# A change to a kernel

A Trainium2 kernel in raw Bass. Each change is traced through the code before it is run; then its result is given, and at the end why.

## The inputs

From the reference program:

~~~python
kernel_name = 'mk_perceiver_d2_seqx_r4_082b63'
~~~

The reference program's inputs, by name, type and shape:

~~~text
x: float32 [8, 64, 512]
ctx_2048: float32 [8, 1601, 512]
itok_BxS_0_1023: int32 [8, 64]
L0_xattn_W_kvc: float32 [512, 128]
L0_xattn_W_dq: float32 [512, 192]
L0_xattn_W_uq: float32 [192, 2048]
L0_xattn_W_qr: float32 [192, 1024]
L0_xattn_W_uk: float32 [128, 2048]
L0_xattn_W_kr: float32 [128, 64]
L0_xattn_W_uv: float32 [128, 2048]
L0_xattn_W_o: float32 [2048, 512]
L0_attn_Wq: float32 [512, 2048]
L0_attn_Wk: float32 [512, 2048]
L0_attn_Wv: float32 [512, 2048]
L0_attn_Wo: float32 [2048, 512]
L0_attn_lambda_init: float32 [16]
L0_ffn_w_gate_up: float32 [4096, 512]
L0_ffn_w_proj: float32 [512, 2048]
L1_xattn_decay: float32 []
L1_xattn_W_in: float32 [512, 512]
L1_xattn_b_in: float32 [512]
L1_xattn_W_out: float32 [512, 512]
L1_xattn_b_out: float32 [512]
L1_xattn_gamma: float32 [512]
L1_xattn_beta: float32 [512]
L1_attn_w_q: float32 [512, 512]
L1_attn_w_k: float32 [128, 512]
L1_attn_w_v: float32 [128, 512]
L1_attn_w_o: float32 [512, 512]
L1_attn_q_gain: float32 [16]
L1_ffn_SU_ug: float32 [512]
L1_ffn_SU_dp: float32 [2048]
L1_ffn_Wscale_ug: float32 [4096]
L1_ffn_Wscale_dp: float32 [512]
L1_ffn_W_up: float32 [2048, 512]
L1_ffn_W_gate: float32 [2048, 512]
L1_ffn_W_down: float32 [512, 2048]
~~~

## The kernel

This version passes the check below. Parts that the changes do not touch are left out, as marked.

~~~python
from contextlib import ExitStack
import numpy as np
import concourse.bass as bass
from concourse import mybir
F32 = mybir.dt.float32
F32R = mybir.dt.float32r
BF16 = mybir.dt.bfloat16
F16 = mybir.dt.float16
I32 = mybir.dt.int32
ALU = mybir.AluOpType
ACT = mybir.ActivationFunctionType
AX = mybir.AxisListType
P = 128
B, S, D = 8, 64, 512
N = B * S
# ... lines 16 to 23 left out
PAIRS = H // 2
# ... lines 25 to 37 left out
    def wait(self, back=0):
# ... lines 39 to 89 left out
        self.bank = ctx.enter_context(nc.psum_tensor("banks", [P, 8, 512], F32))
# ... lines 91 to 97 left out
        self.ln_tr, self.ln_hi, self.ln_lo = self.sem("ln_tr"), self.sem("ln_hi"), self.sem("ln_lo")
# ... lines 99 to 124 left out
    def __init__(self, core, scope, name, transposed=True, dt=F32R, xn=None):
# ... lines 126 to 131 left out
    def __init__(self, core, to, transposed=True, x=None, banks=2):
        self.to, self.x, self.banks = to, core.x if x is None else x, banks
# ... lines 134 to 138 left out
    def vector(self, dve, ch, ahead=None):
# ... lines 140 to 144 left out
    def vector_rest(self, dve, ch, ahead=None):
# ... lines 146 to 182 left out
    def tensor(self, pe):
        c, nc, u = self.c, self.c.nc, self.u
        for m in range(M):
            pe.wait_ge(c.ln_xn, M * u + m + 1)
            if m >= self.banks:
                pe.wait_ge(c.ln_lo, M * self.t + m - self.banks + 1)
            for k in range(C):
                ins = nc.tensor.transpose(c.bank[:, m % self.banks, k * P:(k + 1) * P], self.to.xn[:, m, k * P:(k + 1) * P],
                                          c.ident[:, :])
            ins.then_inc(c.ln_tr, 1)
# ... lines 193 to 241 left out
    def gpsimd(self, pool):
        nc = self.c.nc
        nc.gpsimd.memset(self.ones8[:, :], 1.0).then_inc(self.memsets, 1)
        nc.gpsimd.memset(self.col[:, :, 1], 1.0 / T).then_inc(self.memsets, 1)
        nc.gpsimd.memset(self.col[:, :, 2:32], 0.0).then_inc(self.memsets, 1)
# ... lines 247 to 393 left out
    def gpsimd(self, pool, h):
        c = self.c
        if h == 0:
            pool.wait_ge(self.in_, 32)
        for m in (2 * h, 2 * h + 1):
            pool.wait_ge(self.y_ok, m + 1)
            c.nc.gpsimd.tensor_tensor(c.x[:, m, :], c.x[:, m, :], self.gb[1], ALU.add).then_inc(self.x_beta, 1)
# ... lines 401 to 428 left out
class WindowAttention:
    G, TG = N // 8, 8
# ... lines 431 to 439 left out
    def __init__(self, core, scope, ctxsum):
# ... lines 441 to 462 left out
        self.seg8 = small("seg8", [8, self.G], I32)
        self.seg8f = small("seg8f", [8, 2, self.G], F32)
        self.rep = small("rep", [8, P], F32)
        self.g = small("g", [P, 6, self.G], F32)
        self.jrow = small("jrow", [P, WIN], F32)
        self.vb = small("vb", [P, self.G, WIN], F32)
# ... lines 469 to 473 left out
        with ExitStack() as one:
# ... lines 475 to 479 left out
            self.vt = a("vt", [P, self.G, WIN], F32)
# ... lines 481 to 520 left out
        self.o_out, self.oh_, self.ol_, self.v_done, self.v_hi, self.v_lo = (
            sem("o_out"), sem("oh_"), sem("ol_"), sem("v_done"), sem("v_hi"), sem("v_lo"))
# ... lines 523 to 547 left out
    def sync(self, sp):
# ... lines 549 to 560 left out
        def load(i):
            c.fill(sp, 0, f[0] + 2 + i, [(c.raw[0][:, 0:3 * HD], d["L0_xattn_W_uq"][i, :, :])])
            src = d["L0_xattn_W_qr"][:, i * 2 * ROPE:(i + 1) * 2 * ROPE]
            c.fill(sp, 1, f[1] + 1 + i, [(c.raw[1][:, 0:2 * ROPE], src[0:P, :]), (c.raw[1][:, 2 * ROPE:4 * ROPE], src[QC - P:QC, :])])
            c.fill(sp, 2, f[2] + 2 + i, [(c.raw[2][:, 0:2 * LAT], d["L0_xattn_W_uk"][i, :, :])])
        sp.dma_start(self.segb[:, :], d["itok"].unsqueeze(0).broadcast_to([P, N])).then_inc(self.cs_in, 16)
        load(0)
# ... lines 568 to 577 left out
        for i in range(PAIRS):
            if i < PAIRS - 1:
                load(i + 1)
# ... lines 581 to 671 left out
    def scalar(self, act):
# ... lines 673 to 742 left out
        R = self.G // 4
# ... lines 744 to 766 left out
        act.wait_ge(self.o_out, R)
# ... lines 768 to 806 left out
    def group_masks(self, dve, ch):
# ... lines 808 to 810 left out
        v.tensor_copy(g[:, 0, :], self.c.bank[:, 7, 0:self.G]).then_inc(self.g_out, 1)
# ... lines 812 to 824 left out
    def key_masks(self, dve, ch):
        v, g = self.c.nc.vector, self.g
        wide = lambda a: a.unsqueeze(2).broadcast_to([P, self.G, WIN])
        j = self.jrow[:, :].unsqueeze(1).broadcast_to([P, self.G, WIN])
# ... lines 829 to 848 left out
    def vector(self, dve, ch, following):
# ... lines 850 to 918 left out
        R = self.G // 4
# ... lines 920 to 922 left out
        for r in range(R + 2):
# ... lines 924 to 944 left out
            if r >= 2:
# ... lines 946 to 949 left out
                    at = slice(a * (N // 2) + 16 * (r - 2), a * (N // 2) + 16 * (r - 2) + 16)
                    ins = v.scalar_tensor_tensor(self.qa[:, at, :], self.inv[:, at].unsqueeze(2).broadcast_to([P, 16, H]), self.cm[:, b + a:b + a + 1],
                                                 c.bank[:, 6 + r % 2, a * 2 * P:(a + 1) * 2 * P].rearrange("p (t h) -> p t h", h=H), ALU.mult, ALU.add)
                ins.then_inc(self.o_out, 1)
            if r < R:
                dve.wait_ge(self.e_done, r + 1)
                ch(v.tensor_reduce(mx[:, 1, :], s[:, :, :], AX.X, ALU.add))
                ch.wait()
                ch(v.reciprocal(mx[:, 2, :], mx[:, 1, :]))
                ch.wait()
                ch(v.tensor_tensor(mx[:, 2, :], mx[:, 2, :], self.g[:, 5, g4], ALU.mult))
                ch.wait()
                v.tensor_tensor(s[:, :, :], s[:, :, :], mx[:, 2, :].unsqueeze(2).broadcast_to([P, 4, self.KEYS]), ALU.mult).then_inc(self.p_done, 1)
        def low(i, k):
            for h in range(2):
                dve.wait_ge(self.oh_, 4 * i + 2 * k + h + 1)
                v.tensor_tensor(self.on[k][1][h][:, :], self.qa[:, :, i * 4 + k * 2 + h], self.on[k][0][h][:, :].bitcast(F32), ALU.subtract).then_inc(self.ol_, 1)
        low(0, 0)
        def outputs(i, k, n):
            if n < PAIRS - 1:
                low(i + k, 1 - k)
            for h in range(2):
                dve.wait_ge(self.v_hi, 4 * i + 2 * k + h + 1)
                v.tensor_tensor(self.vo[k][1][h][:, :], c.bank[:, 2 * k + h, :], self.vo[k][0][h][:, :].bitcast(F32), ALU.subtract).then_inc(self.v_lo, 1)
        self.output_rounds(dve, outputs)
        for m in range(M):
            dve.wait_ge(self.y_done, PAIRS + m)
            v.tensor_tensor(c.x[:, m, :], c.x[:, m, :], c.bank[:, 4 + m, :], ALU.add).then_inc(self.y_add, 1)
            dve.wait_ge(self.y_add, m + 1)
            following.vector_stats(ch, m)
    def tensor(self, pe):
        c, nc = self.c, self.c.nc
        f, K8 = self.f, self.KEYS
        self.ln.tensor(pe)
        pe.wait_ge(c.ln_lo, M * self.ln.t + M)
        pe.wait_ge(c.split_lo[2], f[2] + 1)
        for n in range(2):
            cols = lambda t: t[:, n * P:n * P + P]
            w = [t[:, 0:C * 2 * P].rearrange("p (c n) -> p c n", c=C) for t in (c.wh[2], c.wl[2])]
            for j in range(C):
                ins = mm3(nc, c.bank[:, 2 + n, :], (cols(w[0][:, j, :]), cols(w[1][:, j, :])), (self.to.xTh[:, j, :], self.to.xTl[:, j, :]), j == 0, j == C - 1)
            ins.then_inc(self.qc_done, 1)
        def turn(u, js):
            m, j0 = u // 3, 3 * (u % 3)
            if u % 3 == 0 and js[0] == 0:
                pe.wait_ge((self.win_in0, self.win_in1)[m % 2], 16 * (m // 2 + 1))
            for j in js:
                n = 3 * u + j
                if n in (3, 4):
                    pe.wait_ge(self.qc_lo, n - 2)
                if n >= 5:
                    pe.wait_ge(self.t_lo, n - 4)
                for k in range(C):
                    ins = nc.tensor.transpose(c.bank[:, self.TURN_BANKS[n % 5], k * P:(k + 1) * P], self.win[m % 2][:, j0 + j, k * P:(k + 1) * P], c.ident[:, :])
            if js[-1] == 2:
                ins.then_inc(self.t_done, 1)
        def compress(u):
            pe.wait_ge(self.t_lo, 3 * u + 3)
            if u:
                pe.wait_ge(self.kst_out, u)
            w = [t[:, 0:C * LAT].rearrange("p (c n) -> p c n", c=C) for t in (c.wh[0], c.wl[0])]
# ... lines 1011 to 1032 left out
        for u in range(self.UNITS):
# ... lines 1034 to 1044 left out
            if u == 1:
                pe.wait_ge(self.seg_f, 1)
                nc.tensor.matmul(c.bank[:, 7, 0:self.G], self.rep[:, :], self.seg8f[:, 1, :], start=True, stop=True).then_inc(self.g_done, 1)
# ... lines 1048 to 1098 left out
        R = self.G // 4
# ... lines 1100 to 1115 left out
        for r in range(R + 2):
# ... lines 1117 to 1123 left out
            if r < R:
                if r:
                    pe.wait_ge(self.s_read, r)
                for e in range(2):
                    groups = [a * (self.G // 2) + 2 * r + e for a in range(2)]
# ... lines 1129 to 1139 left out
                for q in range(4):
                    g = q // 2 * (self.G // 2) + 2 * r + q % 2
# ... lines 1142 to 1146 left out
                self.cs.tensor_chunk(pe, 2, 2, 3)
                self.cs.tensor_tail(pe, 2, 3)
            if r in self.TURN:
                pe.wait_ge(self.cm_out, self.TURN[r] // 2 * 2)
                self.cs.tensor_turn(pe, self.TURN[r], 5)
            if r == 1:
                self.cs.tensor_chunk(pe, 3, 0, 3)
                self.cs.tensor_chunk(pe, 3, 1, 3)
            if r >= 2:
                pe.wait_ge(self.pt_out, r - 1)
                pe.wait_ge(self.cn_out, r - 1)
                if r >= 4:
                    pe.wait_ge(self.o_out, r - 3)
                for q in range(4):
                    ins = nc.tensor.matmul(c.bank[:, 6 + r % 2, q * P:(q + 1) * P], self.cn[(r - 2) % 3][:, q, :], self.pt[r % 2][:, q, :], start=True, stop=True)
                ins.then_inc(self.o_done, 1)
        def values(i, k, n):
            slot, fill = self.slot_v(k, i)
            pe.wait_ge(c.split_lo[slot], fill)
            for h in range(2):
                pe.wait_ge(self.ol_, 4 * i + 2 * k + h + 1)
                if n >= 2:
                    pe.wait_ge(self.v_lo, 4 * i + 2 * k - 2)
                cols = slice(h * HD, (h + 1) * HD)
                mm3(nc, c.bank[:, 2 * k + h, :], (c.wh[slot][:, cols], c.wl[slot][:, cols]), tuple(part[h][:, :] for part in self.on[k]), True, True).then_inc(self.v_done, 1)
        def outputs(i, k, n):
            if n < PAIRS - 1:
                values(i + k, 1 - k, n + 1)
            slot, fill = self.slot_y(k, i)
            pe.wait_ge(c.split_lo[slot], fill)
            pe.wait_ge(self.v_lo, 4 * i + 2 * k + 2)
            for m in range(M):
                for h in range(2):
                    ins = mm3(nc, c.bank[:, 4 + m, :], tuple(part[h][:, m * P:(m + 1) * P] for part in self.vo[k]),
                              tuple(t[:, h * D:(h + 1) * D] for t in (c.wh[slot], c.wl[slot])), n == 0 and h == 0, n == PAIRS - 1 and h == 1)
                if n == PAIRS - 1 or m == M - 1:
                    ins.then_inc(self.y_done, 1)
        pe.wait_ge(self.o_out, R)
        values(0, 0, 0)
        self.output_rounds(pe, outputs)
class DiffAttention:
    def __init__(self, core, scope, ternary):
        self.c, self.tw = core, ternary
        nc = core.nc
        sb = lambda name, shape, dt: scope.enter_context(nc.sbuf_tensor(name, shape, dt))
        self.to = Normed(core, scope, "da")
        self.ln = LayerNorm(core, self.to, banks=4)
        self.q = sb("da_q", [P, 2, N], F32)
        self.k = sb("da_k", [P, 2, N], F32)
        self.v = sb("da_v", [P, M, 2 * HD], F32)
        self.s = [sb(f"da_s{h}", [P, 8, S], F32) for h in range(2)]
        self.mx = [sb(f"da_max{h}", [P, 8], F32) for h in range(2)]
        self.r = [sb(f"da_r{h}", [P, 2, 8], F32) for h in range(2)]
        self.a = [sb(f"da_a{h}", [P, M, P], F32) for h in range(2)]
        self.at = [sb(f"da_at{h}", [P, M, P], F32) for h in range(2)]
        self.oh = [sb(f"da_oh{h}", [P, N], F32R) for h in range(2)]
        self.ol = [sb(f"da_ol{h}", [P, N], F32R) for h in range(2)]
        self.mask = sb("da_mask", [P, M, S], F32)
        self.lam = sb("da_lam", [P, 3, H], F32)
        sem = lambda name: core.sem("da_" + name)
        self.in_ = sem("in")
        self.proj, self.q_out, self.k_out, self.v_out = sem("proj"), sem("q_out"), sem("k_out"), sem("v_out")
        self.s_done, self.s_sub, self.e_done = sem("s_done"), sem("s_sub"), sem("e_done")
        self.a_done, self.at_done, self.at_out = sem("a_done"), sem("at_done"), sem("at_out")
        self.o_done, self.o_hi, self.o_lo = sem("o_done"), sem("o_hi"), sem("o_lo")
        self.y_done, self.y_add, self.zero, self.lam_e = sem("y_done"), sem("y_add"), sem("zero"), sem("lam_e")
        self.f = list(core.fills)
        for k in range(4):
            core.fills[k] += PAIRS
    def load(self, sp, i, k):
        c, d = self.c, self.c.dram
        if k < 3:
            src = d[("L0_attn_Wq", "L0_attn_Wk", "L0_attn_Wv")[k]].rearrange("(c p) n -> p c n", p=P)[:, :, i * 2 * HD:(i + 1) * 2 * HD]
            c.fill(sp, k, self.f[k] + 1 + i, [(c.raw[k].rearrange("p (c n) -> p c n", c=C), src)])
        else:
# ... lines 1222 to 1239 stand in the diff
                tw.load(sp, 3 * i + 5)
            if i < PAIRS - 2:
                self.load(sp, i + 2, 0)
                tw.load(sp, 3 * i + 6)
                self.load(sp, i + 2, 1)
                self.load(sp, i + 2, 2)
            if i < PAIRS - 1:
                self.load(sp, i + 1, 3)
    FIRST = (0, 2)
    def gpsimd_first(self, pool):
        for k in self.FIRST:
            self.c.split_low(pool, k, self.f[k] + 1)
    def gpsimd(self, pool):
# ... lines 1253 to 1271 stand in the diff
        def out_high(i):
            for h in range(2):
                act.wait_ge(self.o_done, 2 * i + h + 1)
                nc.scalar.copy(self.oh[h][:, :], c.bank[:, 2 + h, :]).then_inc(self.o_hi, 1)
        def queries(i, h):
            act.wait_ge(self.proj, 8 * i + h + 1)
            if i:
                act.wait_ge(self.s_done, i)
            nc.scalar.copy(self.q[:, h, :], c.bank[:, h, :]).then_inc(self.q_out, 1)
        def keys(i, h):
            act.wait_ge(self.proj, 8 * i + h + 3)
            if i:
                act.wait_ge(self.s_done, i)
            nc.scalar.copy(self.k[:, h, :], c.bank[:, h, :]).then_inc(self.k_out, 1)
        def values(i, m):
            act.wait_ge(self.proj, 8 * i + 5 + m)
            if i:
                act.wait_ge(self.o_done, 2 * i)
            nc.scalar.copy(self.v[:, m, :], c.bank[:, m % 2, 0:2 * HD]).then_inc(self.v_out, 1)
        def exponentials(i, h):
            act.wait_ge(self.s_sub, 2 * i + h + 1)
            nc.scalar.activation(self.s[h][:, :, :], self.s[h][:, :, :], ACT.Exp).then_inc(self.e_done, 1)
        def probabilities(i, h):
            act.wait_ge(self.at_done, 2 * i + h + 1)
            nc.scalar.copy(self.at[h][:, :, :], c.bank[:, 2 + h, :].rearrange("p (m q) -> p m q", m=M)).then_inc(self.at_out, 1)
        for i in range(PAIRS):
            last = i == PAIRS - 1
# ... lines 1299 to 1323 stand in the diff
                queries(i, 0)
                if not last:
                    tw.scalar_cast(act, 3 * i + 3)
                queries(i, 1)
                if not last:
                    c.split_high(act, 0, self.f[0] + 2 + i)
                    tw.scalar_abs(act, 3 * i + 3)
                keys(i, 0)
                if not last:
                    tw.scalar_cast(act, 3 * i + 4)
                    tw.scalar_abs(act, 3 * i + 4)
                keys(i, 1)
            if not last:
                act.wait_ge(self.proj, 8 * i + 4)
# ... lines 1338 to 1343 stand in the diff
            values(i, 3)
            tw.scalar_wide(act, 3 * i + 2, 0)
            tw.scalar_sign(act, 3 * i + 2)
            if not last:
                c.split_high(act, 2, self.f[2] + 2 + i)
                tw.scalar_sign(act, 3 * i + 3)
                tw.scalar_wide(act, 3 * i + 3, 0)
            for h in range(2):
                probabilities(i, h)
            if not last:
                tw.scalar_wide(act, 3 * i + 4, 0)
            if i:
                act.wait_ge(self.y_done, M * i)
                c.split_high(act, 3, self.f[3] + 1 + i)
            if not last:
                tw.scalar_sign(act, 3 * i + 4)
        out_high(PAIRS - 1)
# ... lines 1361 to 1366 stand in the diff
        ch(v.reciprocal(self.lam[:, 1, :], self.lam[:, 2, :]))
        ch.wait()
        ch(v.tensor_scalar(self.lam[:, 2, :], self.lam[:, 1, :], -1.0, None, ALU.mult))
        ch.wait()
        dve.wait_ge(self.zero, 2)
        def low(k, n):
            dve.wait_ge(c.split_hi[k], n)
            v.tensor_tensor(c.wl[k][:, :], c.raw[k][:, :], c.wh[k][:, :].bitcast(F32), ALU.subtract).then_inc(c.split_lo[k], 1)
        def out_low(i):
            for h in range(2):
                dve.wait_ge(self.o_hi, 2 * i + h + 1)
                v.tensor_tensor(self.ol[h][:, :], c.bank[:, 2 + h, :], self.oh[h][:, :].bitcast(F32), ALU.subtract).then_inc(self.o_lo, 1)
        def softmax(i):
            dve.wait_ge(self.s_done, i + 1)
            mask = self.mask[:, :, :].rearrange("p m k -> p (m k)").unsqueeze(1).broadcast_to([P, 2, M * S])
            for h in range(2):
                ch(v.scalar_tensor_tensor(self.s[h][:, :, :].rearrange("p (a m) k -> p a (m k)", a=2), c.bank[:, 2:4, h * M * S:(h + 1) * M * S], A_SCALE,
                                          mask, ALU.mult, ALU.add))
            for h in range(2):
                s, mx = self.s[h], self.mx[h]
                if h == 0:
                    ch.wait()
                ch(v.tensor_reduce(mx[:, :], s[:, :, :], AX.X, ALU.max))
                ch.wait()
                v.tensor_tensor(s[:, :, :], s[:, :, :], mx[:, :].unsqueeze(2).broadcast_to([P, 8, S]), ALU.subtract).then_inc(self.s_sub, 1)
            for h in range(2):
                e, r = self.s[h], self.r[h]
                dve.wait_ge(self.e_done, 2 * i + h + 1)
                ch(v.tensor_reduce(r[:, 0, :], e[:, :, :], AX.X, ALU.add))
                ch.wait()
                ch(v.reciprocal(r[:, 1, :], r[:, 0, :]))
                ch.wait()
                ch(v.tensor_scalar(r[:, 1, M:2 * M], r[:, 1, M:2 * M], self.lam[:, 2, i * 2 + h:i * 2 + h + 1], None, ALU.mult))
                ch.wait()
                ch(v.tensor_tensor(e[:, :, :], e[:, :, :], r[:, 1, :].unsqueeze(2).broadcast_to([P, 8, S]), ALU.mult))
                ch.wait()
                if i:
                    dve.wait_ge(self.at_done, 2 * i)
                for p in range(2):
                    rows = slice(p * S, (p + 1) * S)
                    v.tensor_tensor(self.a[h][rows, :, p * S:(p + 1) * S], e[rows, 0:M, :], e[rows, M:2 * M, :], ALU.add).then_inc(self.a_done, 1)
        for i in range(PAIRS):
# ... lines 1409 to 1425 stand in the diff
        out_low(PAIRS - 1)
        dve.wait_ge(tw.q_ok, tw.STEPS)
        for m in range(M):
            dve.wait_ge(self.y_done, M * (PAIRS - 1) + m + 1)
            v.tensor_tensor(c.x[:, m, :], c.x[:, m, :], c.bank[:, 4 + m, :], ALU.add).then_inc(self.y_add, 1)
            dve.wait_ge(self.y_add, m + 1)
            following.vector_stats(ch, m)
    def tensor(self, pe):
        c, nc, tw = self.c, self.c.nc, self.tw
        w = lambda k: (c.wh[k][:, :].rearrange("p (c n) -> p c n", c=C), c.wl[k][:, :].rearrange("p (c n) -> p c n", c=C))
        def project(i):
            pe.wait_ge(self.o_lo, 2 * i + 2)
            pe.wait_ge(c.split_lo[3], self.f[3] + 1 + i)
            for m in range(M):
                for h in range(2):
                    o = tuple(t[h][:, m * P:(m + 1) * P] for t in (self.oh, self.ol))
                    ins = mm3(nc, c.bank[:, 4 + m, :], o, tuple(t[:, h * D:(h + 1) * D] for t in (c.wh[3], c.wl[3])),
                              i == 0 and h == 0, i == PAIRS - 1 and h == 1)
                ins.then_inc(self.y_done, 1)
        def query(h, tokens):
            wh, wl = w(0)
            for j in range(C):
# ... lines 1448 to 1453 stand in the diff
            query(h, slice(0, 2 * P))
        pe.wait_ge(c.ln_lo, M * self.ln.t + M)
        for h in range(2):
            query(h, slice(2 * P, N)).then_inc(self.proj, 1)
        for i in range(PAIRS):
            for k in range(2):
                pe.wait_ge(c.split_lo[k], self.f[k] + 1 + i)
                for h in range(2):
                    if i == 0 and k == 0:
                        continue
                    if k == 1:
                        pe.wait_ge(self.q_out, 2 * i + h + 1)
                    elif i and h == 0:
                        pe.wait_ge(tw.wide_ok, 3 * i + 2)
                    wh, wl = w(k)
                    for j in range(C):
# ... lines 1470 to 1479 stand in the diff
                for b in range(B):
                    for half in range(2):
                        rows, cols, p = slice(half * 64, half * 64 + 64), slice(b * S, (b + 1) * S), b % 2 * S
                        at = h * M * S + b // 2 * S
                        ins = nc.tensor.matmul(c.bank[p:p + S, 2 + half, at:at + S], self.q[rows, h, cols], self.k[rows, h, cols], start=True, stop=True)
            ins.then_inc(self.s_done, 1)
            pe.wait_ge(c.split_lo[2], self.f[2] + 1 + i)
            wh, wl = w(2)
            for m in range(M):
                if m < 2:
                    pe.wait_ge(self.k_out, 2 * i + m + 1)
                else:
                    pe.wait_ge(self.v_out, 4 * i + m - 1)
                for j in range(C):
                    x = tuple(t[:, j, m * P:(m + 1) * P] for t in (self.to.xTh, self.to.xTl))
                    ins = mm3(nc, c.bank[:, m % 2, 0:2 * HD], x, (wh[:, j, :], wl[:, j, :]), j == 0, j == C - 1)
                ins.then_inc(self.proj, 1)
# ... lines 1497 to 1504 stand in the diff
                tw.tensor(pe, 3 * i + 3, 0)
            for h in range(2):
                pe.wait_ge(self.a_done, 4 * i + 2 * h + 2)
                for m in range(M):
                    ins = nc.tensor.transpose(c.bank[:, 2 + h, m * P:(m + 1) * P], self.a[h][:, m, :], c.ident[:, :])
                ins.then_inc(self.at_done, 1)
            if i < PAIRS - 1:
                pe.wait_ge(tw.wide_ok, 3 * i + 4)
                tw.tensor(pe, 3 * i + 4, 0)
            for h in range(2):
                pe.wait_ge(self.at_out, 2 * i + h + 1)
                for m in range(M):
                    ins = nc.tensor.matmul(c.bank[:, 2 + h, m * P:(m + 1) * P], self.v[:, m, h * HD:(h + 1) * HD], self.at[h][:, m, :], start=True, stop=True)
                ins.then_inc(self.o_done, 1)
        project(PAIRS - 1)
def int8_rounding_scales(v, ch, sc):
    ch(v.tensor_scalar(sc[:, 1, :], sc[:, 0, :], 1.0 / 127.0, 1e-5, ALU.mult, ALU.max))
    ch.wait()
    ch(v.reciprocal(sc[:, 2, :], sc[:, 1, :]))
    ch.wait()
def int8_scales(v, ch, sc, src):
    ch(v.tensor_reduce(sc[:, 0, :], src, AX.X, ALU.max, apply_absolute_value=True))
    ch.wait()
    int8_rounding_scales(v, ch, sc)
class Int8Weights:
    QKV = D + 2 * 4 * 32
    ROWS = QKV + D
    WT = ROWS // P
    MAGIC = 12582912.0
    ROW_BANKS = (0, 1, 4)
    READ = 10
# ... lines 1536 to 1552 left out
    def gpsimd(self, pool):
        self.c.nc.gpsimd.memset(self.ones[:, :], 1.0).then_inc(self.set, 1)
# ... lines 1555 to 1558 left out
    def vector_rounded(self, ch, first):
        v, w, G, half = self.c.nc.vector, self.w, self.MAGIC, self.WT // 2
# ... lines 1561 to 1563 left out
        for t in range(0, half) if first else range(half, self.WT):
            ch(v.tensor_scalar(w[:, t, :], w[:, t, :], self.wsc[:, 2, t:t + 1], G, ALU.mult, ALU.add))
    def vector(self, dve, ch, used, read, squares):
        v, w, G = self.c.nc.vector, self.w, self.MAGIC
        ch.wait()
        dve.wait_ge(used, FT)
        v.tensor_scalar(self.wq[:, :, :], w[:, :, :], G, None, ALU.subtract).then_inc(self.wq_ok, 1)
# ... lines 1571 to 1582 left out
    def tensor(self, pe, units):
        c, nc = self.c, self.c.nc
        pe.wait_ge(self.wq_ok, 1)
        for u in units:
            if u == 1:
                pe.wait_ge(self.bc_out, 3)
            if u >= 2:
                pe.wait_ge(self.wt_out, u - 1)
            out = c.bank[:, 4 + (u + 1) % 2, :].bitcast(BF16)
            for k in range(C):
                for n in range(2):
                    ins = nc.tensor.transpose(out[:, (2 * k + n) * P:(2 * k + n + 1) * P], self.wq[:, 2 * u + n, k * P:(k + 1) * P], self.c.identb[:, :])
            ins.then_inc(self.wt_done, 1)
# ... lines 1596 to 1609 left out
class TernaryWeights:
# ... lines 1611 to 1614 left out
    def __init__(self, core, keep, scope):
# ... lines 1616 to 1630 left out
        self.wide_ok, self.sign_ok, self.q_ok = sem("wide_ok"), sem("sign_ok"), sem("q_ok")
    def load(self, sp, s):
        if s >= 2:
            sp.wait_ge(self.cast_ok, s - 1)
        src = self.c.dram["L0_ffn_w_gate_up"][s, :, :] if s < self.GU else self.c.dram["L0_ffn_w_proj"][s - self.GU, :, :]
        sp.dma_start(self.raw[s % 2][:, :], src).then_inc(self.raw_in[s % 2], 16)
    def gpsimd(self, pool):
        nc, half = self.c.nc, P // 2
        nc.gpsimd.memset(self.mean[:, :], 0.0).then_inc(self.mean_ok, 1)
        for g in range(2):
            pool.wait_ge(self.mean_ok, g + 1)
            nc.gpsimd.memset(self.mean[g * half:(g + 1) * half, g * half:(g + 1) * half], 0.5 / GROUP).then_inc(self.mean_ok, 1)
        pool.wait_ge(self.mean_ok, 3)
    def scalar_cast(self, act, s):
        act.wait_ge(self.raw_in[s % 2], 16 * (s // 2 + 1))
        if s >= self.DEEP:
            act.wait_ge(self.q_ok, s - self.DEEP + 1)
        self.c.nc.scalar.copy(self.w[s % self.DEEP][:, :], self.raw[s % 2][:, :]).then_inc(self.cast_ok, 1)
    def scalar_abs(self, act, s):
        act.wait_ge(self.cast_ok, s + 1)
        self.c.nc.scalar.activation(self.ab[s % self.DEEP][:, :], self.w[s % self.DEEP][:, :], ACT.Abs, scale=2.0).then_inc(self.abs_ok, 1)
    def scalar_sign(self, act, s):
        act.wait_ge(self.cast_ok, s + 1)
        self.c.nc.scalar.activation(self.sg[s % self.DEEP][:, :], self.w[s % self.DEEP][:, :], ACT.Sign).then_inc(self.sign_ok, 1)
    def scalar_wide(self, act, s, bank):
        act.wait_ge(self.sum_ok, s + 1)
        self.c.nc.scalar.copy(self.wide[s % self.DEEP][:, :].rearrange("p (a n) -> p a n", a=2), self.c.bank[:, bank:bank + 2, :]).then_inc(self.wide_ok, 1)
    def vector_quantise(self, dve, ch, s):
        v = self.c.nc.vector
        w, a, sg, wide = (t[s % self.DEEP][:, :] for t in (self.w, self.ab, self.sg, self.wide))
        if s < self.GU:
            tiles = self.COLS // P
            at = s % (self.GU // C) * tiles
            out = self.guT[:, at % FT:at % FT + tiles, at // FT, s // (self.GU // C), :]
            w, a = (t.rearrange("p (t n) -> p t n", t=tiles) for t in (w, a))
            sg, wide = (t.rearrange("p (t n) -> p t n", t=tiles) for t in (sg, wide))
        else:
            f = self.COLS // D * (s - self.GU)
            out = self.pT[:, f:f + self.COLS // D, :].rearrange("p f n -> p (f n)")
        dve.wait_ge(self.wide_ok, s + 1)
        ch(v.tensor_scalar(wide, wide, 1e-8, None, ALU.max))
        ch.wait()
        ch(v.tensor_tensor(a, a, wide, ALU.is_gt))
        ch.wait()
        ch(v.tensor_tensor(a, a, wide, ALU.mult))
        ch.wait()
        dve.wait_ge(self.sign_ok, s + 1)
        ch(v.tensor_tensor(a, a, sg, ALU.mult))
        ch.wait()
        ch(v.tensor_tensor(a, a, w, ALU.subtract))
        ch.wait()
        v.tensor_tensor(out, w, a, ALU.add).then_inc(self.q_ok, 1)
    def tensor(self, pe, s, bank):
        c, nc = self.c, self.c.nc
        if s == 0:
            pe.wait_ge(self.mean_ok, 3)
        pe.wait_ge(self.abs_ok, s + 1)
        for n in range(2):
            ins = nc.tensor.matmul(c.bank[:, bank + n, :], self.mean[:, :], self.ab[s % self.DEEP][:, n * D:(n + 1) * D], start=True, stop=True)
        ins.then_inc(self.sum_ok, 1)
# ... lines 1691 to 1717 left out
    def tensor(self, pe, n):
        if n == 0:
            pe.wait_ge(self.first_in, self.first)
        if n == self.HALF:
            pe.wait_ge(self.w_in, 32)
        self.c.nc.tensor.matmul(self.bank(n), self.matrix[:, :], self.w[n], start=True, stop=True).then_inc(self.done, 1)
# ... lines 1724 to 1912 left out
class Int8Attention:
    NH, KVH, W = 16, 4, 32
    OUT_BANKS = ((4, 5), (0, 1), (2, 3), (4, 5))
    NB = NH + KVH
    QKV = Int8Weights.QKV
    EPS = float(np.finfo(np.float32).eps)
    def __init__(self, core, scope, weights, summary, roots, ffn, turner, before):
        self.c, self.weights, self.sa, self.roots, self.ffn, self.turner, self.before = core, weights, summary, roots, ffn, turner, before
# ... lines 1921 to 1924 left out
        NH, W, NB = self.NH, self.W, self.NB
# ... lines 1926 to 1985 left out
    def gpsimd(self, pool):
        g = self.c.nc.gpsimd
        pool.wait_ge(self.tab_in, 48)
        g.tensor_copy(self.mask4[:, :, :], self.mask[:, :].unsqueeze(1).broadcast_to([P, 4, S])).then_inc(self.set, 1)
# ... lines 1990 to 2086 left out
    def vector(self, dve, ch):
        c, v, G, W, NH, NB = self.c, self.c.nc.vector, Int8Weights.MAGIC, self.W, self.NH, self.NB
        x, rt, ffn, sa, before = self.sa.y, self.roots, self.ffn, self.sa, self.before
# ... lines 2090 to 2094 left out
        def rounded(h):
            ch.wait()
            int8_rounding_scales(v, ch, self.asc[:, :, 2 * h:2 * h + 2])
            for m in (2 * h, 2 * h + 1):
                v.tensor_scalar(x[m], x[m], self.asc[:, 2, m:m + 1], G, ALU.mult, ALU.add).then_inc(self.xr_ok, 1)
# ... lines 2100 to 2143 left out
        def context(m):
# ... lines 2145 to 2156 left out
            v.tensor_scalar(y, y, ysc[:, 2, :], G, ALU.mult, ALU.add).then_inc(self.yr_ok, 1)
# ... lines 2158 to 2387 left out
    def gpsimd(self, pool):
        g = self.c.nc.gpsimd
        pool.wait_ge(self.tab_in, 16 * 5)
        g.tensor_copy(self.h_p[:, :], self.h128[:, :]).then_inc(self.ready, 1)
        g.tensor_scalar(self.h_m[:, :], self.h128[:, :], -1.0, None, ALU.mult).then_inc(self.ready, 1)
        g.tensor_scalar(self.out_scale[:, :], self.out_scale[:, :], 1.0 / float(np.sqrt(np.float32(F0))), None, ALU.mult).then_inc(self.ready, 1)
class HadamardFFN:
# ... lines 2395 to 2424 left out
    def load(self, sp, t):
        if t >= self.RING:
            self.wait_low(sp, t - self.RING)
        sp.dma_start(self.raw[t % self.RING], self.c.dram["L1_ffn_W_up"][t, :, :]).then_inc(self.raw_in[t % self.RING], 16)
# ... lines 2429 to 2433 left out
    def sync_first(self, sp):
        for t in range(self.AHEAD):
            self.load(sp, t)
    def sync(self, sp):
        for t in range(self.AHEAD, FT):
            self.load(sp, t)
# ... lines 2440 to 2453 left out
    def gpsimd(self, pool):
        g, c = self.c.nc.gpsimd, self.c
        for t in range(FT):
            pool.wait_ge(self.hh_ok, t + 1)
            if t >= 2:
                pool.wait_ge(self.y_done, t - 1)
            g.tensor_tensor(self.hp[1][t % 2][:, :], self.h[t % 2][:, :], self.hp[0][t % 2][:, :].bitcast(F32), ALU.subtract).then_inc(self.hl_ok, 1)
        for m in range(2):
            pool.wait_ge(self.t_ok, m + 1)
            g.tensor_tensor(c.x[:, m, :], c.x[:, m, :], self.t[:, m, :], ALU.add).then_inc(self.y_ok_pool, 1)
# ... lines 2464 to 2649 left out
def build(nc, dram, out):
    with ExitStack() as ctx:
        core = Core(nc, ctx, dram)
        ready = core.sem("out_stored")
        sums = ContextSums(core)
        with ExitStack() as keep:
            with ExitStack() as sems:
                core.recycle_scope, core.recycled = sems, []
                with ExitStack() as scope:
                    window = WindowAttention(core, scope, sums)
                with ExitStack() as scope:
                    ternary = TernaryWeights(core, keep, scope)
                    diff = DiffAttention(core, scope, ternary)
            first_sems, core.recycled = core.recycled, None
            with ExitStack() as scope:
                ffn0 = TernaryFFN(core, scope, ternary, sums)
        assert first_sems == list(range(first_sems[0], first_sems[0] + len(first_sems)))
        cleared = core.sem("first_sems_cleared")
        roots = Roots(core)
        summary = SummaryAttention(core, sums, ffn0, roots)
        weights1 = ffn0.iw
        with ExitStack() as late:
            down = DownWeights(core, late, ffn0.down)
            tables = HadamardTables(core, late)
            ffn1 = HadamardFFN(core, down, tables, roots)
            with ExitStack() as scope:
                heads = Int8Attention(core, scope, weights1, summary, roots, ffn1, ffn0.down, ffn0)
                ffn1.place_norm(heads.xn, heads.xm)
            with ExitStack() as scope:
                ffn1.place(scope)
        after_window = lambda eng: eng.wait_ge(window.y_add, M)
        after_diff = lambda eng: eng.wait_ge(diff.y_add, M)
        after_ffn0 = lambda eng: eng.wait_ge(ffn0.y_ok, M)
        after_cleared = lambda eng: eng.wait_ge(cleared, 1)
        with nc.Block() as block:
            @block.sync
            def _(sp):
                sums.sync_decay(sp)
                window.sync_ids(sp)
                sp.dma_start(core.ident[:, :], dram["ident"]).then_inc(core.const_in, 16)
# ... lines 2690 to 2695 stand in the diff
                sp.wait_ge(ternary.q_ok, ternary.STEPS)
                ffn0.cy.sync(sp)
                after_diff(sp)
                turned = ffn0.down
                turned.load_first(sp)
                sp.wait_ge(ffn0.cy.s_done, 2)
                turned.load_second(sp)
                sp.wait_ge(ffn0.u_done, weights1.READ)
                weights1.sync(sp)
                after_cleared(sp)
                sp.wait_ge(ffn0.hl_ok, FT)
                sp.wait_ge(ffn0.sq_ok, FT)
                summary.sync(sp)
                after_ffn0(sp)
                heads.sync(sp)
                tables.sync(sp)
                ffn1.sync_first(sp)
                for n in range(FT):
                    turned.store(sp, n)
                down.sync(sp)
                ffn1.sync(sp)
                for m, stored in enumerate((ffn1.y_ok_pool, ffn1.y_ok_pool, ffn1.y_ok, ffn1.y_ok)):
                    sp.wait_ge(stored, m % 2 + 1)
                    sp.dma_start(out[m, :, :], core.x[:, m, :]).then_inc(ready, 16)
                sp.wait_ge(ready, 16 * M)
            @block.gpsimd
# ... lines 2722 to 2727 stand in the diff
                after_diff(pool)
                ffn0.gpsimd_squares(pool)
                pool.sem_clear(range(first_sems[0], first_sems[-1] + 1)).then_inc(cleared, 1)
                after_cleared(pool)
                heads.gpsimd_minus(pool)
                summary.gpsimd(pool, 0)
                after_ffn0(pool)
                heads.gpsimd_set(pool)
                summary.gpsimd(pool, 1)
                heads.gpsimd(pool)
                tables.gpsimd(pool)
                heads.gpsimd_values(pool)
                pool.wait_ge(heads.v_ok, 4 * M)
                ffn1.gpsimd_first(pool)
                ffn1.gpsimd(pool)
            @block.scalar
            def _(act):
                sums.scalar(act)
                act.wait_ge(core.const_in, 16 * 3)
                nc.scalar.copy(core.identb[:, :], core.ident[:, :]).then_inc(core.identb_ok, 1)
                window.ln.scalar_std(act)
                window.scalar_weights(act)
                window.ln.scalar_turned(act)
                window.scalar(act)
                diff.scalar_first(act)
                after_window(act)
                diff.scalar(act)
                ffn0.ln.scalar_ready(act)
                after_diff(act)
                ffn0.scalar(act, roots, cleared)
                heads.scalar(act)
                ffn1.scalar(act)
            @block.vector
            def _(dve):
                ch = Chain(dve, core.dve_step)
                dve.wait_ge(core.const_in, 16 * 3)
                window.ids(dve, ch)
                dve.wait_ge(core.x_in, 32)
                window.ln.vector(dve, ch, lambda eng: window.weights_low(eng, 2, C * 2 * P))
                window.vector(dve, ch, diff.ln)
                after_window(dve)
                diff.ln.vector_rest(dve, ch)
                diff.vector(dve, ch, ffn0.ln)
                after_diff(dve)
                ffn0.vector(dve, ch)
                after_cleared(dve)
                heads.vector(dve, ch)
                ffn1.vector(dve, ch)
            @block.tensor
            def _(pe):
# ... lines 2778 to 2783 stand in the diff
                pe.wait_ge(diff.y_add, 1)
                for j in range(2):
                    ffn0.cy.tensor_state(pe, j)
                after_diff(pe)
                ffn0.tensor(pe, summary, cleared)
                heads.tensor(pe)
                ffn1.tensor(pe)
def kernel(**inputs):
    import concourse.bacc as bacc
    from concourse.bass_utils import run_bass_kernel_spmd
    nc = bacc.Bacc("TRN2", target_bir_lowering=False, num_devices=1)
    data = {n: np.ascontiguousarray(a) for n, a in inputs.items()}
    data["x"] = data["x"].reshape(M, P, D)
    data["ctx_2048"] = data["ctx_2048"].reshape(B * T, D)
    data["itok"] = data.pop("itok_BxS_0_1023").reshape(N)
    data["L1_xattn_decay"] = data["L1_xattn_decay"].reshape(1, 1)
    uq = data["L0_xattn_W_uq"].reshape(QC, PAIRS, 2, HD)
    data["L0_xattn_W_uq"] = np.ascontiguousarray(np.concatenate(
        [uq[:P].transpose(1, 0, 2, 3).reshape(PAIRS, P, 2 * HD), uq[P:].transpose(1, 2, 0, 3).reshape(PAIRS, P, HD)], axis=2))
    dq = data["L0_xattn_W_dq"]
    data["L0_xattn_W_dq"] = np.ascontiguousarray(np.concatenate([dq, dq[:, P:]], axis=1))
    data["L0_xattn_W_uk"] = np.ascontiguousarray(data["L0_xattn_W_uk"].reshape(LAT, PAIRS, 2, HD).transpose(1, 3, 2, 0).reshape(PAIRS, HD, 2 * LAT))
    gu, proj = data["L0_ffn_w_gate_up"].T, data["L0_ffn_w_proj"].T
    data["L0_ffn_w_gate_up"] = np.ascontiguousarray(gu.reshape(C, P, 4, 1024).transpose(0, 2, 1, 3).reshape(16, P, 1024))
    data["L0_ffn_w_proj"] = np.ascontiguousarray(proj.reshape(8, 2, P, D).transpose(0, 2, 1, 3).reshape(8, P, 1024))
    for n in ("L1_xattn_W_in", "L1_xattn_W_out"):
        data[n] = np.ascontiguousarray(data[n].T)
    data["L1_attn_w_q"] = np.ascontiguousarray(data["L1_attn_w_q"].reshape(4, 4, 32, D).transpose(1, 0, 2, 3).reshape(D, D))
# ... lines 2812 to 2824 left out
~~~

## The check

Each version is built for the chip and then run in the instruction-level simulator with its race detector on. The run must end, and the outputs must be finite and agree with the reference within bounds. A version can fail by a data race, a semaphore race, a deadlock, NaN or inf, wrong values, a read of memory that it has not written, or a refusal by the build. The simulator fills memory that was never written with NaN and refuses most reads of bytes that still belong to an earlier tile.

## Change 1, to the kernel above

~~~diff
--- before.py
+++ after.py
@@ -1222,18 +1222,18 @@
             src = d["L0_attn_Wo"].rearrange("(h p) n -> p h n", p=P)[:, i * 2:i * 2 + 2, :]
             c.fill(sp, k, self.f[k] + 1 + i, [(c.raw[k].rearrange("p (h n) -> p h n", h=2), src)])
     def sync_first(self, sp):
+        for s in range(2):
+            self.tw.load(sp, s)
         for k in range(4):
             self.load(sp, 0, k)
+        for s in (2, 3):
+            self.tw.load(sp, s)
     def sync(self, sp):
         d, tw = self.c.dram, self.tw
         sp.dma_start(self.mask[:, :, :], d["causal"].unsqueeze(1).broadcast_to([P, M, S])).then_inc(self.in_, 16)
         sp.dma_start(self.lam[:, 0, :], d["L0_attn_lambda_init"].unsqueeze(0).broadcast_to([P, H])).then_inc(self.in_, 16)
-        for s in range(2):
-            tw.load(sp, s)
         for k in range(3):
             self.load(sp, 1, k)
-        for s in (2, 3):
-            tw.load(sp, s)
         for i in range(PAIRS):
             if i < PAIRS - 1:
                 tw.load(sp, 3 * i + 4)
@@ -1253,19 +1253,23 @@
         nc = self.c.nc
         for h in range(2):
             nc.gpsimd.memset(self.a[h][:, :, :], 0.0).then_inc(self.zero, 1)
-        self.tw.gpsimd(pool)
         pool.wait_ge(self.c.ln_xn, M * (self.ln.u + 1))
         for k in (1, 3):
             self.c.split_low(pool, k, self.f[k] + 1)
     def scalar_first(self, act):
+        for s in range(2):
+            self.tw.scalar_cast(act, s)
+            self.tw.scalar_abs(act, s)
         for k in self.FIRST:
             self.c.split_high(act, k, self.f[k] + 1)
         self.ln.scalar_ready(act)
+        self.tw.scalar_wide(act, 0, 0)
     def scalar(self, act):
         c, nc, tw = self.c, self.c.nc, self.tw
         self.ln.scalar_std(act)
         c.split_high(act, 1, self.f[1] + 1)
         self.ln.scalar_turned(act)
+        tw.scalar_sign(act, 0)
         act.wait_ge(self.in_, 32)
         nc.scalar.activation(self.lam[:, 1, :], self.lam[:, 0, :], ACT.Exp, scale=-1.0).then_inc(self.lam_e, 1)
         c.split_high(act, 3, self.f[3] + 1)
@@ -1299,25 +1303,18 @@
             if i:
                 out_high(i - 1)
             if i == 0:
-                tw.scalar_cast(act, 0)
-                tw.scalar_abs(act, 0)
+                tw.scalar_wide(act, 1, 2)
+                tw.scalar_sign(act, 1)
                 queries(0, 0)
-                tw.scalar_cast(act, 1)
-                tw.scalar_abs(act, 1)
+                tw.scalar_cast(act, 2)
+                tw.scalar_abs(act, 2)
                 queries(0, 1)
                 c.split_high(act, 0, self.f[0] + 2)
-                tw.scalar_wide(act, 0, 4)
-                tw.scalar_sign(act, 0)
+                tw.scalar_cast(act, 3)
                 keys(0, 0)
-                tw.scalar_cast(act, 2)
-                tw.scalar_abs(act, 2)
+                tw.scalar_abs(act, 3)
                 keys(0, 1)
-                tw.scalar_wide(act, 1, 6)
-                tw.scalar_sign(act, 1)
-                tw.scalar_cast(act, 3)
-                tw.scalar_abs(act, 3)
                 tw.scalar_cast(act, 4)
-                tw.scalar_abs(act, 4)
             else:
                 tw.scalar_cast(act, 3 * i + 2)
                 tw.scalar_abs(act, 3 * i + 2)
@@ -1338,6 +1335,8 @@
                 c.split_high(act, 1, self.f[1] + 2 + i)
             values(i, 0)
             values(i, 1)
+            if i == 0:
+                tw.scalar_abs(act, 4)
             exponentials(i, 0)
             values(i, 2)
             exponentials(i, 1)
@@ -1361,6 +1360,7 @@
     def vector(self, dve, ch, following):
         c, nc, tw = self.c, self.c.nc, self.tw
         v = nc.vector
+        tw.vector_quantise(dve, ch, 0)
         dve.wait_ge(self.lam_e, 1)
         ch(v.tensor_scalar(self.lam[:, 2, :], self.lam[:, 1, :], 1.0, None, ALU.add))
         ch.wait()
@@ -1409,17 +1409,15 @@
             last = i == PAIRS - 1
             if i:
                 out_low(i - 1)
-            tw.vector_quantise(dve, ch, 3 * i)
+            if i:
+                tw.vector_quantise(dve, ch, 3 * i)
             if not last:
                 low(0, self.f[0] + 2 + i)
-            if i:
-                tw.vector_quantise(dve, ch, 3 * i + 1)
+            tw.vector_quantise(dve, ch, 3 * i + 1)
             softmax(i)
             if not last:
                 low(1, self.f[1] + 2 + i)
                 low(2, self.f[2] + 2 + i)
-            if i == 0:
-                tw.vector_quantise(dve, ch, 1)
             tw.vector_quantise(dve, ch, 3 * i + 2)
             if i:
                 low(3, self.f[3] + 1 + i)
@@ -1448,6 +1446,7 @@
                 cols = slice(h * HD, (h + 1) * HD)
                 ins = mm3(nc, c.bank[:, h, tokens], (wh[:, j, cols], wl[:, j, cols]), (self.to.xTh[:, j, tokens], self.to.xTl[:, j, tokens]), j == 0, j == C - 1)
             return ins
+        pe.wait_ge(tw.wide_ok, 1)
         pe.wait_ge(c.split_lo[0], self.f[0] + 1)
         pe.wait_ge(c.ln_lo, M * self.ln.t + 2)
         for h in range(2):
@@ -1470,10 +1469,10 @@
                         cols = slice(h * HD, (h + 1) * HD)
                         ins = mm3(nc, c.bank[:, h, :], (wh[:, j, cols], wl[:, j, cols]), (self.to.xTh[:, j, :], self.to.xTl[:, j, :]), j == 0, j == C - 1)
                     ins.then_inc(self.proj, 1)
-                if i == 0:
-                    tw.tensor(pe, k, 4 + 2 * k)
             if i:
                 pe.wait_ge(self.o_lo, 2 * i)
+            else:
+                pe.wait_ge(tw.wide_ok, 2)
             for h in range(2):
                 pe.wait_ge(self.q_out, 2 * i + h + 1)
                 pe.wait_ge(self.k_out, 2 * i + h + 1)
@@ -1497,8 +1496,6 @@
             pe.wait_ge(self.v_out, 4 * i + 4)
             tw.tensor(pe, 3 * i + 2, 0)
             if i:
-                if i == 1:
-                    pe.wait_ge(tw.wide_ok, 2)
                 project(i - 1)
             if i < PAIRS - 1:
                 pe.wait_ge(tw.wide_ok, 3 * i + 3)
@@ -2690,6 +2687,7 @@
                 sp.dma_start(core.x[:, :, :], dram["x"].rearrange("m p d -> p m d")).then_inc(core.x_in, 16)
                 sp.dma_start(core.onehot[:, :], dram["onehot"]).then_inc(core.x_in, 16)
                 window.sync(sp)
+                sp.wait_ge(window.o_out, window.G // 4)
                 diff.sync_first(sp)
                 after_window(sp)
                 diff.sync(sp)
@@ -2722,6 +2720,8 @@
             def _(pool):
                 ch = Chain(pool, core.pool_step)
                 window.gpsimd(pool, ch)
+                pool.wait_ge(window.ol_, 2 * PAIRS)
+                ternary.gpsimd(pool)
                 diff.gpsimd_first(pool)
                 after_window(pool)
                 diff.gpsimd(pool)
@@ -2778,6 +2778,8 @@
                 pe.wait_ge(core.const_in, 16 * 3)
                 pe.wait_ge(core.identb_ok, 1)
                 window.tensor(pe)
+                for s in range(2):
+                    ternary.tensor(pe, s, 2 * s)
                 after_window(pe)
                 diff.ln.tensor(pe)
                 diff.tensor(pe)
~~~

### Trace

1. The hunks, in order.
- `sync_first`: `tw.load` 0 and 1 go before the four fills, 2 and 3 after; they leave `sync`. Touches `tw.raw`, `raw_in`, `cast_ok`.
- `gpsimd`: the `mean` memsets leave this method.
- `scalar_first`: gains cast and abs for s=0,1 and `scalar_wide(act, 0, 0)` (banks 0,1). `scalar` gains `scalar_sign(act, 0)` after `ln.scalar_turned`.
- ACT at i=0: `scalar_wide(act, 1, 2)` (banks 2,3) and sign 1 come first. Casts 2 and 3 and abs 2, 3 and 4 move; abs 4 goes after `values(i, 1)`.
- DVE: `vector_quantise` 0 leads `vector`, and 1 goes before `softmax(0)`.
- PE: waits `wide_ok` 1 before queries and `wide_ok` 2 before the first scores. The two `tw.tensor(pe, k, 4 + 2 * k)` calls and the i==1 wait are removed.
- Block code: SP waits `window.o_out` for G//4 = 16. Pool waits `window.ol_` for 2*PAIRS, then runs `ternary.gpsimd`. PE runs `ternary.tensor(pe, s, 2 * s)` for s=0,1 before `after_window`.

2. Constants. N = 512, M = 4, G = 64, R = 16. The slice of 2*P columns viewed as 16 tokens by H gives H = 16, so PAIRS = 8. `ol_` rises 2 per pair, 16 in all, so the Pool wait can be met and means that every `low` is done. `o_out` rises once per round from r=2 to 17, which makes 16.

3. Can the early work deadlock? SP's `load(sp, 2)` needs `cast_ok` 1. ACT gives it after `window.scalar`, from raw 0, which is loaded first. The fills between are the old ones. ACT's `scalar_wide(act, 0, 0)` needs `sum_ok` 1; PE gives it after `window.tensor`, with `mean_ok` 3 from Pool and `abs_ok` 1 from ACT itself, issued earlier in `scalar_first`. `sum_ok` 2 needs `abs_ok` 2, also issued earlier. The window's PE and Pool code stands before these new points. No cycle here.

4. Does DVE's leading `vector_quantise(dve, ch, 0)` block? It needs `wide_ok` 1, from `scalar_first`, and `sign_ok` 1, which follows `ln.scalar_turned`. DVE has already run `diff.ln.vector_rest`, so the LN work does not wait behind it. PE's `wide_ok` 2 wait comes after its i=0 query and key projections; ACT's wide 1 stands before `queries(0, 0)` and needs only `sum_ok` 2. Quantise 1 then needs wide 1 and sign 1, both issued. `low(0, ...)` before it needs `split_high(act, 0, ...)`, which follows `queries(0, 1)`; that needs `proj` 2, already available from PE. This closes.

5. Cast order. `scalar_cast` of s waits for `q_ok` s-DEEP+1; DEEP is left out. The old order ran cast 4 before `exponentials(0, 0)`, while quantise 1 stood behind `softmax(0)`. Its passing therefore requires q_ok at most 1 for s=4, so DEEP is at least 4. The new cast 4 needs at most `q_ok` 1, and quantise 0 is earlier now. The abs 4 move is before its consumer `tw.tensor(pe, 3 * i + 4, 0)`.

6. Are banks 0-3 free when PE writes the first sums? Window values use `2 * k + h`, that is 0-3. Its outputs wait `v_lo` for 4i+2k+2, reaching 16 at the last pair, so DVE has finished reading those banks. DVE's subtraction itself needs `v_hi`, so ACT has read too. The y sums stay in 4-7, which DVE reads for `y_add`. These banks are disjoint from the new writes.

7. How long must the sums stay in 0-3? After the two `ternary.tensor` calls PE runs `diff.ln.tensor(pe)`. Its object is `LayerNorm(core, self.to, banks=4)`, and it writes `c.bank[:, m % self.banks, k * P:(k + 1) * P]` for m=0..3 and k=0..3: all 512 columns of banks 0,1,2,3. With M=4 and banks=4, `if m >= self.banks` never holds, so the only wait is `ln_xn`.

8. Banks 0,1 (s=0). ACT reads them in `scalar_first`, before `self.ln.scalar_std(act)` in `scalar`. The statistic must exist before the normalised x that `ln_xn` announces; the lines producing it are left out. The Trainium skill's PSUM page calls the ScalarE queue strict FIFO, so the std instruction follows the wide copy. That points to an intact sum 0, and `pe.wait_ge(tw.wide_ok, 1)` guards the queries.

9. Banks 2,3 (s=1). Who reads them, and when? `tw.scalar_wide(act, 1, 2)` stands inside the i=0 trip of `DiffAttention.scalar`. Before it ACT runs `scalar_std`, `split_high` 1, `scalar_turned`, sign 0, the exponential and `split_high` 3. `scalar_turned` handles the transposed x that PE has put in banks 0-3. PE's `wide_ok` 2 wait comes only before the scores, long after `ln.tensor`. So at m=2 the transposes overwrite bank 2, at m=3 bank 3. The transposes lie between `sum_ok` 2 and the read.

10. Could the copy still take the sum first? It would have to run before LN's transposes. ACT issues std earlier than the copy, then has `scalar_turned` before it; the high half of xT comes from these banks, so that step needs the transposes. Its body is left out, but no printed wait holds PE's m=2 and m=3 transposes for wide 1. On the expected ACT order all four transposes are complete before `scalar_wide(act, 1, 2)`. That order also makes the overwrite ordered with the read: a stale operand, not overlapping accesses. The transposed elements are written and finite, so no NaN arises. `sum_ok` is at 2, so the copy proceeds.

11. What does this do to the numbers? `wide` for s=1 should hold the local mean of |w|, from 2|w| times 0.5/GROUP. It holds normalised x, of order 1 with both signs. `max` with 1e-8 turns the negatives into 1e-8. Where x is positive and above 2|w| the comparison gives 0; elsewhere the magnitude becomes 1e-8 or an unrelated x value. The expression w + (a·sign − w) then writes almost zero or unrelated values into `guT` for all of unit s=1: 128 x 1024 of the gate/up weights, one unit of 16. FFN output feeds everything after it.

12. SBUF placement. `TernaryWeights` is built after the window's scope is released, so its `raw`, `w`, `ab` and `mean` may share bytes with window tensors such as `vo` or `qa`. The three new guards (`o_out` 16, `ol_` 16, ACT queue order after `window.scalar`) look chosen for that. The early `w` and `ab` writes would race with PE's last reads of `vo` if they overlapped. The allocation lines that decide this are left out; no race is claimed.

13. Weighing. The clobbered sum of step 9 follows from printed lines on every expected schedule, and gives finite, wrong ternary weights with ordered accesses. A data race from SBUF overlap is possible but not shown. The forecast is that the run ends and the outputs disagree with the reference, because `ln.tensor` replaces banks 2 and 3 before `scalar_wide(act, 1, 2)` reads them.

Verdict before the run: it gives wrong values (chance of passing: 5 in 100).

### Result

The version failed with a data race.

~~~text
PsumBankConflict: PSUM bank conflict (core 0): Activation READ(banks) and the earlier DVE READ(banks) both use PSUM bank 2, partitions 0-31, and nothing orders them: the earlier instruction is DVE instruction #394 and engine Activation is only synchronized with DVE instructions through #391.
Prior Instruction I-3356 : DVE TensorTensor wait:S[ln_hi]>=7 out=[dt.float32r@da_xT_low_set+256:[[2048, 128], [512, 4], [1, 128]]] in=[dt.float32@banks_set+1024:[[4096, 128], [1, 512]], dt.float32@da_xT_high_set+256:[[2048, 128], [512, 4], [1, 128]]] op=AluOpType.subtract  update:S[ln_lo]++1
Current Instruction I-1490 : ACT TensorCopy wait:S[tw_sum_ok]>=2 out=[dt.bfloat16@tw_wide1_set:[[1024, 128], [1, 1024]]] in=[dt.float32@banks_set+1024:[[4096, 128], [1, 1024]]]  update:S[tw_wide_ok]++1
~~~

## Trying a fix

Steps 7 and 9 found the late read, but step 10 wrongly called the accesses ordered. The prior instruction, I-3356, is DVE #394: it waits `ln_hi` 7, subtracts the high half of `da_xT` from bank 2 (offset 1024) and raises `ln_lo`. The current one, I-1490, is `tw.scalar_wide(act, 1, 2)`, waiting only `sum_ok` 2, while Activation knows DVE through #391. By then `diff.ln.tensor` has replaced the sum. The moved copy line is at fault. A repair can copy sum 1 before those transposes and make PE wait for it; another wait before the late copy would leave wrong data. Placing it beside copy 0 keeps the early sums. The wait for `wide_ok` 1 is late in the same way, so one wait for 2 before `diff.ln.tensor` covers both sums.

~~~diff
--- before.py
+++ after.py
@@ -1264,5 +1264,6 @@
             self.c.split_high(act, k, self.f[k] + 1)
         self.ln.scalar_ready(act)
-        self.tw.scalar_wide(act, 0, 0)
+        for s in range(2):
+            self.tw.scalar_wide(act, s, 2 * s)
     def scalar(self, act):
         c, nc, tw = self.c, self.c.nc, self.tw
@@ -1304,5 +1305,4 @@
                 out_high(i - 1)
             if i == 0:
-                tw.scalar_wide(act, 1, 2)
                 tw.scalar_sign(act, 1)
                 queries(0, 0)
@@ -2782,4 +2782,5 @@
                     ternary.tensor(pe, s, 2 * s)
                 after_window(pe)
+                pe.wait_ge(ternary.wide_ok, 2)
                 diff.ln.tensor(pe)
                 diff.tensor(pe)
~~~

Both sums are copied out before PE may transpose into banks 0-3, so the later DVE reads follow the copies through PE. The new wait closes no cycle: `abs_ok` 2 precedes both copies on ACT, and `sum_ok` 2 precedes the wait on PE. Copy 1 now writes `wide` earlier, but only after PE's window matmuls. The main risk is a second fault in the left-out placement or in the reordered casts, hidden until now. Chance of passing: 82 in 100.

The patched version passed the check.

The pass confirms that both copies can stand before the transposes and that no other fault fails the check; the patched version was not run on a chip. This is a cure, and the early sums stay. The words "late in the same way" went too far for `wide_ok` 1: copy 0 already stood before `self.ln.scalar_std(act)` on ACT, which by step 8 comes before the transposes (the lines that raise `ln_xn` are left out), and the message names copy 1 alone. The later PE waits for `wide_ok` 1 and 2 are now redundant and could go. No hunk was tested alone.

## Why change 1 failed

The rule is in the message and in the Trainium skill's PSUM page: two engines on one bank and quadrant conflict, reads against reads included. Before the change, sum 1 went to banks 6 and 7 after the LayerNorm, which uses only banks 0 to 3.

A run on a chip could go wrong too: an overlap in time raises `PSUM_COLLISION` and spoils the reads, and even without overlap the copy takes transposed x (not run).

The trace in hindsight. Step 10 went wrong at "That order also makes the overwrite ordered with the read: a stale operand, not overlapping accesses." It considered only PE as the other user of the banks. The printed `pe.wait_ge(c.ln_lo, M * self.ln.t + M)` shows that a low-half step follows, and the wait on `ln_lo` under `if m >= self.banks` in the LayerNorm's `tensor` shows that this step is what frees a bank. ACT's printed waits after `scalar_turned` up to the copy name `cast_ok`, `in_` and `sum_ok`, but no `ln_lo`; the bodies of `scalar_turned` and `split_high` are left out, and the message shows that they supply no sufficient order.

Step 13 repeated the error with "ordered accesses" and ranked wrong values first, though the checker stops at the conflicting read, before outputs are compared.

Steps 7 and 9 correctly found the reused banks and the misplaced wait. The lost sum they describe is likely real, but no run reached the comparison with it; in the patched version PE waits for `wide_ok` 2 first. Step 12's SBUF doubt was never a finding.

To carry over. When a PSUM read is moved past another stage's reuse of its bank, list every other engine that reads or writes the same bank and 32-partition quadrant in that stage, and require an order against each one, directly or through another engine, readers included; coming after the writer does not by itself order the read against another engine's read.
